# A change to a kernel

A Trainium2 kernel in raw Bass. Each change is traced through the code before it is run; then its result is given, and at the end why.

## The inputs

The reference program's inputs, by name, type and shape:

~~~text
x: float32 [12500, 64]
src: int32 [200000]
dst: int32 [200000]
edge_type_4: int32 [200000]
edge_weight: float32 [200000]
L0_gnn_W1: float32 [64, 64]
L0_gnn_b1: float32 [64]
L0_gnn_W2: float32 [64, 64]
L0_gnn_b2: float32 [64]
L1_gnn_W: float32 [4, 64, 64]
L1_gnn_b: float32 [4, 64]
L1_gnn_w_ih: float32 [192, 64]
L1_gnn_w_hh: float32 [192, 64]
L1_gnn_b_ih: float32 [192]
L1_gnn_b_hh: float32 [192]
L2_gnn_W1: float32 [64, 64]
L2_gnn_b1: float32 [64]
L2_gnn_W2: float32 [64, 64]
L2_gnn_b2: float32 [64]
L3_gnn_W: float32 [64, 128]
L3_gnn_b: float32 [64]
L3_gnn_gamma: float32 [64]
L3_gnn_beta: float32 [64]
~~~

## The kernel

This version passes the check below. Parts that the changes do not touch are left out, as marked.

~~~python
import math
from contextlib import ExitStack
import concourse.bass as bass
from concourse import mybir
F32 = mybir.dt.float32
I32 = mybir.dt.int32
BF16 = mybir.dt.bfloat16
ALU = mybir.AluOpType
ACT = mybir.ActivationFunctionType
AX_X = mybir.AxisListType.X
P = 128
N = 12500
E = 200000
D = 64
TYPES = 4
STEPS = 4
SLOPE = 0.3
EPS = 1e-5
CH = 2
NB = -(-N // P)
NBX = NB + 2 * CH
NCH = NB // CH
ROWS = -(-E // P)
VISITS = ROWS - 1 + NB
VT = -(-VISITS // P)
GRP = 10
HALF = GRP // 2
PITCH = D + 1
BANK = 512
GROUPS = VISITS // GRP
# ... lines 31 to 37 stand in the diff
IN_ROWS = [ROWS - ODD_BATCHES * GRP, ODD_BATCHES * GRP]
# ... lines 39 to 45 stand in the diff
for _n in range(EDGE):
    SUMS_AT.append(SUMS_AT[-1] + GROUPS + (SLOTS if _n in WRITES_SUMS else 0))
STAT_CH = 14
# ... lines 49 to 53 left out
S_MEAN, S_VAR, S_ROOT, S_SCALE, S_SHIFT, S_TMP = range(6)
# ... lines 55 to 60 left out
def gnn_kernel(nc, x, dst_rows, src_cols, type_cols, row_ends, batch_ends, L0_W1, L0_b1, L0_W2, L0_b2, L1_Wt, L1_b,
               L1_wih, L1_whh, L1_bih, L1_bhh, L2_W1, L2_b1, L2_W2, L2_b2, L3_Wt, L3_b, L3_gamma, L3_beta, out):
    def dram(name, shape, dt):
        return nc.dram_tensor(name, shape, dt).ap()
    tab_gin = dram("tab_gin", [P * NBX, D], F32)
# ... lines 66 to 71 stand in the diff
    with ExitStack() as ctx:
        def sb(name, shape, dt=F32):
            return ctx.enter_context(nc.sbuf_tensor(name, shape, dt))
        def sem(name):
            return ctx.enter_context(nc.semaphore(name))
        def sems(*names):
            return [sem(n) for n in names]
        def cut(t, at, shape):
            names = "abcd"[:len(shape)]
# ... lines 81 to 87 stand in the diff
        IDX = sb("IDX", [P, VT * P], I32)
        IDX4 = sb("IDX4", [P, VT * P], I32)
        LISTS = sb("LISTS", [P, GROUPS * LPG], I32)
        OH = sb("OH", [P, 2, GRP, P])
        TEMP = sb("TEMP", [P, 4736])
        ZERO = sb("ZERO", [1, BANK], BF16)
        CNT = sb("CNT", [P, NBX])
        DINV = sb("DINV", [P, NBX])
        SA = sb("SA", [P, NBX])
        SB = sb("SB", [P, NBX])
        IDENT = sb("IDENT", [P, P])
# ... lines 99 to 106 left out
        BJ = sb("BJ", [P, VT])
# ... lines 108 to 114 left out
        HITS = sb("HITS", [P, 2, NCH])
        DUE = sb("DUE", [P, 2])
# ... lines 117 to 123 stand in the diff
        BG3 = sb("BG3", [PITCH, CH * 4 * D], BF16)
        ONE16 = sb("ONE16", [PITCH, P], BF16)
        WT = sb("WT", [PITCH, TYPES * D])
        W01 = sb("W01", [D, D])
        B01 = sb("B01", [D, 1])
        W02 = sb("W02", [PITCH, D])
        W2 = sb("W2", [D, 2, D])
        W3 = sb("W3", [D, 2, D])
        W3A = sb("W3A", [D, D])
        BC = sb("BC", [P, 5, D])
        ST = sb("ST", [P, 6, D])
# ... lines 135 to 141 stand in the diff
            (0, GROUPS), (CHUNK_AT, SLOTS), (FREE_AT, BATCHES), (LAST_AT, 2), (APART_AT, SLOTS // 2)))
        PICK = cut(TEMP, 0, [2, CH, P])
        XG = cut(TEMP, 512, [2, CH * P])
        XT = cut(TEMP[0:PITCH, :], 1024, [2, CH * P])
        R1 = cut(TEMP[0:PITCH, :], 1536, [2, CH * P])
        RZ = cut(TEMP, 2048, [2, CH, P])
# ... lines 148 to 157 stand in the diff
        DL16 = OHf[:, VT * P:VT * P + VT * P // 2].bitcast(BF16).rearrange("p (g e) -> p g e", g=VT)
        DVIS = cut(TEMP, 0, [VT, P])
        LOW = RINGF[:, NB * D:NB * D + VT * P].bitcast(I32)
        BLK = TEMP[0:1, 0:VT * P].bitcast(I32)
# ... lines 162 to 164 left out
        AT = SLOT1
        OTS = cut(TEMP, 0, [2, GRP, P])
        DROW = TEMP[:, 2 * GRP * P:3 * GRP * P].bitcast(BF16).rearrange("p (h u e) -> p h u e", h=2, u=GRP)
# ... lines 168 to 183 stand in the diff
        ps_stat = bank(4)[:, 0:STAT]
        ps_lane = bank(7)[:, 0:1]
        ends_in, x_in, w_in, typ_in, more_in = sems("ends_in", "x_in", "w_in", "typ_in", "more_in")
        iota_done, vnum_set, dve_done, below, totals, rows_known, rows_in = sems(
            "iota_done", "vnum_set", "dve_done", "below", "totals", "rows_known", "rows_in")
        cols_done, turned, tabled, blk_out, blk_in, loc_set, dloc_cast, dloc_out, due_set, due_turned = sems(
            "cols_done", "turned", "tabled", "blk_out", "blk_in", "loc_set", "dloc_cast", "dloc_out", "due_set",
            "due_turned")
        centred, squared, varred, rooted, normed, idx_set, table_out = sems(
            "centred", "squared", "varred", "rooted", "normed", "idx_set", "table_out")
        pool_go, pe_go, dve_go, act_go = sems("pool_go", "pe_go", "dve_go", "act_go")
        weights_set, root_deg, more_clear, at_in = sems("weights_set", "root_deg", "more_clear", "at_in")
        rows_gated = sems("rows_gated0", "rows_gated1")
        rows_other = sems("rows_other0", "rows_other1")
        onehot = sems("onehot0", "onehot1")
        batch_in, ring_free, product, sums, table_ready = sems(
            "batch_in", "ring_free", "product", "sums", "table_ready")
# ... lines 201 to 210 stand in the diff
        e_turned, e_picked, e_joined, e_squared, e_times, e_scaled, e_onehot, e_acted, e_product, e_counted, e_added = (
            sem(f"e_{n}") for n in ("turned", "picked", "joined", "squared", "times", "scaled", "onehot",
                                    "acted", "product", "counted", "added"))
        result, stored = sems("result", "stored")
# ... lines 215 to 217 left out
        def positions(eng, span, *stages):
# ... lines 219 to 247 left out
        def later(v, least=1):
            return not isinstance(v, int) or v >= least
        def group_cols(t, g):
            return t[:, bass.ds(g * GRP, GRP)]
        def chunk_of(t, c):
            return t[:, bass.ds(c, CH), :]
        def by_block(table, width):
            return table.rearrange("(p b t) f -> p b (t f)", p=P, b=NBX, t=width // D)
# ... lines 256 to 262 stand in the diff
                     (W02[0:D, :], L0_W2), (W02[D:D + 1, :], L0_b2.rearrange("(a n) -> a n", a=1)),
                     (WT[0:D, :], L1_Wt), (WT[D:D + 1, :], L1_b),
                     (WG[0:D, 0:3 * D], L1_wih), (WG[D:P, 0:2 * D], L1_whh[:, 0:2 * D]),
                     (WG[D:P, 3 * D:4 * D], L1_whh[:, 2 * D:3 * D]),
# ... lines 267 to 336 left out
            sp.wait_ge(bn_ready, 1)
            def load_kept(g, h, i):
# ... lines 339 to 347 stand in the diff
            kw = dict(allow_small_or_imprecise_dtypes=True)
            nc.gpsimd.iota(IOTAR[:, :], [[1, P]], base=0, channel_multiplier=0, **kw).then_inc(iota_done, 1)
            nc.gpsimd.iota(VIS[:, :], [[P, VT]], base=0, channel_multiplier=1, **kw).then_inc(iota_done, 1)
            nc.gpsimd.iota(BND[:, :], [[P, NB]], base=P, channel_multiplier=0, **kw).then_inc(iota_done, 1)
            nc.gpsimd.iota(IOB[:, :], [[1, NB]], base=1, channel_multiplier=0, **kw).then_inc(iota_done, 1)
# ... lines 353 to 361 left out
            def gather(n, table, index, pitch):
                rows, turn = rows_of(n)
# ... lines 364 to 408 left out
        def _(act):
# ... lines 410 to 421 left out
            def no_groups(p):
                pass
            def copied(n, rows):
                def stage(s, odd, i, tail):
                    act.wait_ge(s_turned, n * SLOTS + s + 1)
                    if later(s, 2) or n:
                        act.wait_ge(s_gated, n * SLOTS + s - 1)
                    nc.scalar.copy(XG[0:rows, odd, :], ps_t[0:rows, :]).then_inc(s_copied, 1)
                return stage
            def copied2(n, func):
                def stage(s, odd, i, tail):
                    act.wait_ge(s_turned2, n * SLOTS + s + 1)
                    if later(s, 2) or n:
                        act.wait_ge(s_made, n * SLOTS + s - 1)
                    nc.scalar.activation(XT[0:D, odd, :], ps_t2[0:D, :], func).then_inc(s_copied2, 1)
                return stage
            def hidden(s, odd, i, tail):
# ... lines 439 to 460 stand in the diff
                    c = act.value_load(CHUNK[:, bass.ds(s, 1)], min_val=0, max_val=NB + CH)
                    act.wait_ge(done, turn * SLOTS + s + 1)
                    nc.scalar.dma_start(chunk_of(by_block(table, width), c),
                                        TW[:, odd, 0:CH * width].rearrange("p (c f) -> p c f", c=CH)
                                        ).then_inc(sent[odd], 16)
                return stage
            def typed(n):
                def stage(s, odd, i, tail):
                    act.wait_ge(s_made, n * SLOTS + s + 1)
                    if later(s, 2) or n:
# ... lines 471 to 487 stand in the diff
                act.wait_ge(rows[h], turn * (16 * IN_ROWS[h]) + count * 16)
                act.sem_inc(batch_in, 1)
            def square(g, h):
                act.wait_ge(e_joined, g + 1)
                nc.scalar.activation(JOINED[:, h, :, D:P], JOINED[:, h, :, 0:D], ACT.Square).then_inc(e_squared, 1)
# ... lines 493 to 505 left out
        def _(pe):
# ... lines 507 to 533 left out
            def products(n, width, slots, pitch):
                def group(p, h):
                    g, base = 2 * p + h, 2 * BANK * h
                    at = load_many(LOC, g, BANK + (HALF - 1) * PITCH)
                    rows = load_many(slots, g, (RING_ROWS - 1) * pitch)
                    needed = pe.value_load(LOC[:, bass.ds(g * LPG + GRP, 1)], min_val=1, max_val=BATCHES)
                    pe.wait_ge(onehot[h], n * SPAN + p + 1)
                    pe.sem_inc(pe_go, 1)
                    zero(base)
                    pe.wait_ge(batch_in, n * BATCHES + needed)
                    for u in range(GRP):
                        ins = accumulate(base, at[u], width, OH[:, h, u, :], RINGF[:, bass.ds(rows[u], width)])
                    ins.then_inc(product, 1)
                def span(p):
                    for h in range(2):
                        group(p, h)
                return span
            def turn(n, width):
                def stage(s, odd, i, tail):
                    pe.wait_ge(s_picked, n * SLOTS + s + 1)
                    pe.sem_inc(pe_go, 1)
                    pe.wait_ge(s_copied, n * SLOTS + s)
                    pe.sem_inc(pe_go, 1)
                    for k in range(CH):
                        ins = nc.tensor.transpose(ps_t[0:width, k * P:(k + 1) * P], PICK[:, odd, k, 0:width],
                                                  IDENT[:, :])
                    ins.then_inc(s_turned, 1)
                return stage
            def turn2(n):
                def stage(s, odd, i, tail):
                    pe.wait_ge(s_feat, n * SLOTS + s + 1)
                    pe.sem_inc(pe_go, 1)
                    pe.wait_ge(s_copied2, n * SLOTS + s)
                    pe.sem_inc(pe_go, 1)
                    for k in range(CH):
                        ins = nc.tensor.transpose(ps_t2[0:D, k * P:(k + 1) * P], NEXT[:, odd, k, :], IDENT[:, :])
                    ins.then_inc(s_turned2, 1)
                return stage
# ... lines 572 to 600 stand in the diff
            def make(n, out_, rows, weights, done, turn_):
                def stage(s, odd, i, tail):
                    pe.wait_ge(s_copied2, n * SLOTS + s + 1)
                    pe.sem_inc(pe_go, 1)
                    if later(s) or turn_:
                        pe.wait_ge(done, turn_ * SLOTS + s)
                        pe.sem_inc(pe_go, 1)
                    for k in range(CH):
                        ins = nc.tensor.matmul(out_[:, k, :], XT[0:rows, odd, k * P:(k + 1) * P], weights,
                                               start=True, stop=True)
                    ins.then_inc(s_made, 1)
                return stage
            pe.wait_ge(tabled, 2)
# ... lines 614 to 627 stand in the diff
                      (2, make(LAST, ps_vu, D, W3[:, :, :].rearrange("p a f -> p (a f)"), s_conv, 2)),
                      (1, turn2(LAST)))
# ... lines 630 to 632 left out
            def pick_u(g, h):
                at = load_many(AT, g, (NB - 1) * P)
# ... lines 635 to 637 left out
                for u in range(GRP):
                    ins = nc.tensor.matmul(ps_u[:, h, u // HALF, u % HALF, :], OTS[:, h, u, :],
                                           Af[:, D:][:, bass.ds(at[u], D)], start=True, stop=True)
                ins.then_inc(e_picked, 1)
            def total_group(g, h):
# ... lines 643 to 645 left out
                for u in range(GRP):
                    ins = nc.tensor.matmul(ps_stat[:, bass.ds(g, 1)], JOINED[:, h, u, :],
# ... lines 648 to 671 left out
        def _(dve):
            count = [0]
            def link(ins):
                count[0] += 1
                ins.then_inc(dve_done, 1)
                dve.wait_ge(dve_done, count[0])
# ... lines 678 to 696 left out
            V.tensor_reduce(CNTB[:, :], BELOW[:, :, :], AX_X, ALU.add).then_inc(below, 1)
            dve.wait_ge(totals, 1)
            link(V.tensor_tensor(TS[:, :], ps[:, 0:NB], IOB[:, :], ALU.add))
            for g in range(VT):
                link(V.tensor_scalar(CNTB[:, 0:NB - 1], TS[:, 0:NB - 1], VIS[:, g:g + 1], 0.0, ALU.is_le, ALU.add,
                                     accum_out=BJ[:, g:g + 1]))
            link(V.tensor_tensor(TJF[:, :], VIS[:, :], BJ[:, :], ALU.subtract))
            V.tensor_scalar(TJ[:, :], TJF[:, :], float(ROWS - 1), None, ALU.min).then_inc(rows_known, 1)
            link(V.tensor_scalar(BJ128[:, :], BJ[:, :], float(P), None, ALU.mult))
# ... lines 706 to 714 stand in the diff
            link(V.scalar_tensor_tensor(IDX[:, :], LOW, float(NBX), IDX[:, :], ALU.mult, ALU.add))
            V.scalar_tensor_tensor(IDX4[:, :], IDX[:, :], float(TYPES), IDX4[:, :], ALU.mult, ALU.add
                                   ).then_inc(idx_set, 1)
            dve.wait_ge(squared, 1)
            V.tensor_reduce(SA[:, 0:NB], SUMS, AX_X, ALU.add).then_inc(varred, 1)
            dve.wait_ge(rooted, 1)
            link(V.reciprocal(SB[:, 0:NB], SB[:, 0:NB]))
            V.scalar_tensor_tensor(FEAT, H, 0.0, over_f(SB), ALU.max, ALU.mult).then_inc(normed, 1)
            dve.wait_ge(rows_in, 16 * VT)
            for g in range(VT):
                ins = V.tensor_scalar(DVIS[:, g, :], EB[:, g, :], BJ128[:, g:g + 1], None, ALU.subtract)
# ... lines 726 to 837 left out
            def chunk(s):
                return dve.value_load(CHUNK[:, bass.ds(s, 1)], min_val=0, max_val=NB + CH)
            def sums_of(c):
                return chunk_of(A3, c)[:, :, 0:D]
            def feat_of(c):
                return chunk_of(A3, c)[:, :, D:P]
            def pick(n, clear):
                def stage(s, odd, i, tail):
                    c = chunk(s)
                    if later(s, 2) or n:
                        dve.wait_ge(s_turned, n * SLOTS + s - 1)
                        dve.sem_inc(dve_go, 1)
                    dve.wait_ge(sums, summed(n, s, tail))
                    dve.sem_inc(dve_go, 1)
                    width = D if n == GIN else P
                    V.tensor_copy(PICK[:, odd, :, 0:width], chunk_of(A3, c)[:, :, 0:width]).then_inc(s_picked, 1)
                    if clear:
                        dve.wait_ge(s_picked, n * SLOTS + s + 1)
# ... lines 856 to 925 stand in the diff
                    by = DINV[:, bass.ds(c, CH)].unsqueeze(2).broadcast_to([P, CH, D])
                    dve.wait_ge(s_made, n * SLOTS + s + 1)
                    dve.sem_inc(dve_go, 1)
                    dve.wait_ge(sent[odd], n * (8 * SLOTS) + i * 16)
                    dve.sem_inc(dve_go, 1)
                    dve.wait_ge(sums, SUMS_AT[n] + (GROUPS if tail else 2 * (s + lag) + 2) + s)
                    V.tensor_tensor(sums_of(c), ps_conv, by, ALU.mult).then_inc(sums, 1)
                    V.tensor_tensor(TW[:, odd, 0:CH * D].rearrange("p (c f) -> p c f", c=CH), ps_conv, by, ALU.mult
                                    ).then_inc(s_conv, 1)
                return stage
            def normal(c, to, k, ins_at):
                for b in range(CH):
                    ins = V.scalar_tensor_tensor(to[:, b:b + 1, :], A3[:, bass.ds(c + b, 1), 0:D],
                                                 DINV[:, bass.ds(c + b, 1)], ps_b[k].unsqueeze(1), ALU.mult, ALU.add)
                ins.then_inc(ins_at, 1)
            def conv_in(s, odd, i, tail):
                c = chunk(s)
                dve.wait_ge(sums, summed(CONV, s, tail))
                dve.sem_inc(dve_go, 1)
                dve.wait_ge(s_turned2, CONV * SLOTS + s - 1)
                dve.sem_inc(dve_go, 1)
# ... lines 947 to 962 stand in the diff
                dve.sem_inc(dve_go, 1)
# ... lines 964 to 982 stand in the diff
            V.scalar_tensor_tensor(MASK, DLOC[:, :], P - 0.5, MASK, ALU.is_lt, ALU.mult).then_inc(mask_set, 1)
            def turned_onehots(g, h, i):
                dve.wait_ge(drow_in[h], i * 16 + 16)
                if later(g, 2):
# ... lines 987 to 989 left out
            def load_rows(g):
                rows = []
                for q in range(QUADS):
                    _, regs = nc.values_load_multi_w_load_instructions(
                        SLOT[:, bass.ds(g * LPG + 4 * q, 4)], engines=[mybir.EngineType.DVE], min_val=0,
                        max_val=(RING_ROWS - 1) * D, skip_runtime_bounds_check_because="rows of the ring")
# ... lines 996 to 1051 left out
            def edge_add(g, h):
                into, _ = window(g)
# ... lines 1054 to 1066 left out
                edge_add(GROUPS - 2 + h, h)
            dve.wait_ge(e_added, GROUPS + 1)
# ... lines 1069 to 1075 stand in the diff
    from concourse.bass_utils import run_bass_kernel_spmd
    a = {k: np.asarray(v) for k, v in inputs.items()}
    xp = np.zeros((NBX * P, D), np.float32)
# ... lines 1079 to 1106 left out
~~~

## The check

Each version is built for the chip and then run in the instruction-level simulator with its race detector on. The run must end, and the outputs must be finite and agree with the reference within bounds. A version can fail by a data race, a semaphore race, a deadlock, NaN or inf, wrong values, a read of memory that it has not written, or a refusal by the build. The simulator fills memory that was never written with NaN and refuses most reads of bytes that still belong to an earlier tile.

## Change 1, to the kernel above

~~~diff
--- before.py
+++ after.py
@@ -31,7 +31,7 @@
 SPAN = GROUPS // 2
 SLOTS = SPAN + NCH
 PEEL = 6
-RING = 20
+RING = 30
 RING_ROWS = RING * GRP
 BATCHES = -(-ROWS // GRP)
 ODD_BATCHES = BATCHES // 2
@@ -39,7 +39,7 @@
 REACH = (GRP - 1 + NB - 1) // GRP + 1
 BY_GRP = (6554, 16)
 BY_SPAN = (3277, 16)
-BY_RING = (1311, 18)
+BY_RING = (874, 18)
 GIN, GATED, MIXED, CONV, LAST, EDGE = 0, (1, 2, 3), 4, 5, 6, 7
 WRITES_SUMS = {GIN: 0, 1: 0, 2: 0, 3: 0, MIXED: 4, CONV: 1}
 SUMS_AT = [1]
@@ -66,6 +66,8 @@
     tab_gated = [dram(f"tab_gated{i}", [P * NBX * TYPES, D], F32) for i in range(2)]
     tab_gcn = [dram(f"tab_gcn{i}", [P * NBX, D], F32) for i in range(2)]
     tab_edge = dram("tab_edge", [P * NBX, D], F32)
+    x_gin = dram("x_gin", [P, NBX, D], F32)
+    x_last = dram("x_last", [P, NBX, D], F32)
     kept = dram("kept", [P, VISITS, D], F32)
     blk_dram = dram("blk_dram", [VT, P], I32)
     dloc_dram = dram("dloc_dram", [VT * P, P], BF16)
@@ -81,7 +83,6 @@
             lens = dict(zip(names[1:], shape[1:]))
             return t[:, at:at + math.prod(shape)].rearrange(f"p ({' '.join(names)}) -> p {' '.join(names)}", **lens)
         ps = ctx.enter_context(nc.psum_tensor("ps", [P, 8 * BANK], F32))
-        X = sb("X", [P, NBX, D])
         RINGF = sb("RINGF", [P, RING_ROWS * PITCH])
         A = sb("A", [P, NBX * P])
         DLOC = sb("DLOC", [P, VT * P])
@@ -117,7 +118,8 @@
         LASTROW = sb("LASTROW", [P, BATCHES], I32)
         ONES = sb("ONES", [P, P])
         NONE = sb("NONE", [P, CH, D])
-        XS = sb("XS", [P, CH, D])
+        XS = sb("XS", [P, 2, CH, D])
+        XIN = sb("XIN", [P, 2, CH, D])
         EPSC = sb("EPSC", [P, 1])
         WG = sb("WG", [P, 4 * D])
         BG = sb("BG", [1, 2, 4 * D])
@@ -135,7 +137,7 @@
         Af = A[:, :]
         A3 = Af.rearrange("p (b f) -> p b f", f=P)
         SUMS, FEAT = A3[:, 0:NB, 0:D], A3[:, 0:NB, D:P]
-        H = cut(RINGF, 0, [NB, D])
+        H, X0 = cut(RINGF, 0, [NB, D]), cut(RINGF, NB * D + VT * P, [NB, D])
         RING1 = RINGF[:, :].rearrange("p (r f) -> p r f", f=PITCH)
         LOC, SLOT, SLOT1, MORE = (LISTS[32 * k:32 * k + 1, :] for k in range(4))
         FIRST, CHUNK, FREE, LASTS, APART = (MORE[:, at:at + n] for at, n in (
@@ -148,10 +150,10 @@
         NN = cut(TEMP, 2560, [2, CH, D])
         NEXT = cut(TEMP, 2816, [2, CH, D])
         DZ = cut(TEMP, 3072, [CH, D])
-        CEN = cut(TEMP, 3200, [CH, D])
-        SQ = cut(TEMP, 3328, [CH, D])
-        LN = cut(TEMP, 3456, [4, CH])
+        CEN = cut(TEMP, 3200, [2, CH, D])
+        SQ = cut(TEMP, 3456, [CH, D])
         TW = cut(TEMP, 3584, [2, CH * TYPES * D])
+        LN = cut(TEMP, 4608, [2, 4, CH])
         OHf = OH[:, :, :, :].rearrange("p a u e -> p (a u e)")
         BELOW = cut(TEMP, 0, [NB, VT])
         EB = OHf[:, 0:VT * P].bitcast(I32).rearrange("p (g e) -> p g e", g=VT)
@@ -168,16 +170,18 @@
         TOTAL = TEMP[:, 3 * GRP * P:3 * GRP * P + P]
         JOINED = OH
         LOADED, SCALED, ACTED = (cut(RINGF, k * 2 * GRP * D, [2, GRP, D]) for k in range(3))
+        X3 = cut(RINGF, 6 * GRP * D, [NB, D])
         def bank(k):
             return ps[:, k * BANK:(k + 1) * BANK]
         places = ps[:, 0:4 * BANK].rearrange("p (h a c) -> p h a c", h=2, a=2)
         ps_g = places[:, :, :, 0:HALF * PITCH].rearrange("p h a (u f) -> p h a u f", u=HALF)
         ps_u = places[:, :, :, 0:HALF * D].rearrange("p h a (u f) -> p h a u f", u=HALF)
         ps_ramp = [bank(2 * h)[:, BANK - P:BANK] for h in range(2)]
-        ps_t, ps_t2 = bank(4)[:, 0:CH * P], bank(6)[:, 0:CH * P]
-        ps_gate = bank(5).rearrange("p (c f) -> p c f", c=CH)
-        ps_hid, ps_x = bank(5)[0:D, 0:CH * P], bank(5)[:, CH * P:CH * P + CH * D].rearrange("p (c f) -> p c f", c=CH)
-        ps_b = [bank(4 + k)[:, 0:D] for k in range(2)]
+        ps_t, ps_t2 = bank(4)[:, 0:CH * P], bank(4)[:, CH * P:2 * CH * P]
+        ps_gate = [bank(5 + k).rearrange("p (c f) -> p c f", c=CH) for k in range(2)]
+        ps_hid = [bank(5 + k)[0:D, 0:CH * P] for k in range(2)]
+        ps_x = [bank(5 + k)[:, CH * P:CH * P + CH * D].rearrange("p (c f) -> p c f", c=CH) for k in range(2)]
+        ps_b = [bank(5 + k)[:, 0:D] for k in range(2)]
         ps_type = bank(7).rearrange("p (c f) -> p c f", c=CH)
         ps_conv = bank(7)[:, 0:CH * D].rearrange("p (c f) -> p c f", c=CH)
         ps_vu = bank(7)[:, 0:CH * P].rearrange("p (c f) -> p c f", c=CH)
@@ -201,10 +205,13 @@
         s_picked, s_turned, s_copied, s_gated = sems("s_picked", "s_turned", "s_copied", "s_gated")
         s_relu, s_hidden, s_sig, s_pre, s_tanh, s_mix = sems(
             "s_relu", "s_hidden", "s_sig", "s_pre", "s_tanh", "s_mix")
-        s_ln, s_cen, s_sq, s_root, s_feat = sems("s_ln", "s_cen", "s_sq", "s_root", "s_feat")
+        s_xs, s_sum, s_cen, s_sq, s_root, s_rstd, s_feat = sems(
+            "s_xs", "s_sum", "s_cen", "s_sq", "s_root", "s_rstd", "s_feat")
         s_turned2, s_copied2, s_made, s_typed, s_conv = sems(
             "s_turned2", "s_copied2", "s_made", "s_typed", "s_conv")
         sent = sems("sent0", "sent1")
+        x_come, x_out = sems("x_come0", "x_come1"), sems("x_out0", "x_out1")
+        x3_in = sem("x3_in")
         kept_out, kept_in, drow_in = (sems(f"{n}0", f"{n}1") for n in ("kept_out", "kept_in", "drow_in"))
         stat_wide, stat_sum, stat_var, stat_root, bn_ready, mask_set = sems(
             "stat_wide", "stat_sum", "stat_var", "stat_root", "bn_ready", "mask_set")
@@ -256,7 +263,7 @@
         @block.sync
         def _(sp):
             sp.dma_start(ENDS[:, :], row_ends).then_inc(ends_in, 16)
-            sp.dma_start(X[:, :, :], x).then_inc(x_in, 16)
+            sp.dma_start(X0, x[:, 0:NB, :]).then_inc(x_in, 16)
             sp.dma_start(IDX[:, :], src_cols).then_inc(typ_in, 16)
             sp.dma_start(IDX4[:, :], type_cols).then_inc(typ_in, 16)
             loads = [(W01[:, :], L0_W1), (B01[:, :], L0_b1.rearrange("(p a) -> p a", a=1)),
@@ -339,9 +346,12 @@
                 if later(g, 2):
                     sp.wait_ge(e_times, g - 1)
                 sp.dma_start(LOADED[:, h, :, :], kept[:, bass.ds(g * GRP, GRP), :]).then_inc(kept_in[h], 16)
+            for h in range(2):
+                sp.wait_ge(x_out[h], SLOTS * 16)
+            sp.dma_start(X3, x_last[:, 0:NB, :]).then_inc(x3_in, 16)
             groups_apart(sp, load_kept)
             sp.wait_ge(result, 1)
-            sp.dma_start(out, X[:, 0:NB, :]).then_inc(stored, 16)
+            sp.dma_start(out, X3).then_inc(stored, 16)
             sp.wait_ge(stored, 16)
         @block.gpsimd
         def _(pool):
@@ -439,22 +449,38 @@
                 act.wait_ge(s_gated, s + 1)
                 if later(s, 2):
                     act.wait_ge(s_hidden, s - 1)
-                nc.scalar.activation(R1[0:D, odd, :], ps_hid, ACT.Relu, bias=B01[:, 0:1]).then_inc(s_relu, 1)
+                nc.scalar.activation(R1[0:D, odd, :], ps_hid[odd], ACT.Relu, bias=B01[:, 0:1]).then_inc(s_relu, 1)
             def root(turn):
                 def stage(s, odd, i, tail):
                     act.wait_ge(s_cen, turn * SLOTS + s + 1)
                     for k in range(CH):
-                        nc.scalar.activation(SQ[:, k, :], CEN[:, k, :], ACT.Square, scale=0.125,
-                                             accum_out=LN[:, 1, k:k + 1]).then_inc(s_sq, 1)
+                        nc.scalar.activation(SQ[:, k, :], CEN[:, odd, k, :], ACT.Square, scale=0.125,
+                                             accum_out=LN[:, odd, 1, k:k + 1]).then_inc(s_sq, 1)
                     act.wait_ge(s_sq, (turn * SLOTS + s + 1) * CH)
-                    nc.scalar.activation(LN[:, 2, :], LN[:, 1, :], ACT.Sqrt, bias=EPSC[:, 0:1]).then_inc(s_root, 1)
+                    nc.scalar.activation(LN[:, odd, 2, :], LN[:, odd, 1, :], ACT.Sqrt, bias=EPSC[:, 0:1]).then_inc(s_root, 1)
                 return stage
             def gates(n):
                 def stage(s, odd, i, tail):
                     act.wait_ge(s_gated, n * SLOTS + s + 1)
-                    nc.scalar.activation(RZ[:, odd, :, :], ps_gate[:, :, 0:2 * D], ACT.Sigmoid).then_inc(s_sig, 1)
+                    nc.scalar.activation(RZ[:, odd, :, :], ps_gate[odd][:, :, 0:2 * D], ACT.Sigmoid).then_inc(s_sig, 1)
+                return stage
+            def bent(n):
+                def stage(s, odd, i, tail):
                     act.wait_ge(s_pre, ((n - 1) * SLOTS + s) * 2 + 2)
-                    nc.scalar.activation(ps_gate[:, :, 0:D], NN[:, odd, :, :], ACT.Tanh).then_inc(s_tanh, 1)
+                    nc.scalar.activation(ps_gate[odd][:, :, 0:D], NN[:, odd, :, :], ACT.Tanh).then_inc(s_tanh, 1)
+                return stage
+            def fetch(table, turn):
+                def stage(s, odd, i, tail):
+                    c = act.value_load(CHUNK[:, bass.ds(s, 1)], min_val=0, max_val=NB + CH)
+                    if later(s, 2) or turn:
+                        act.wait_ge(s_xs, turn * SLOTS + s - 1)
+                    nc.scalar.dma_start(XIN[:, odd, :, :], chunk_of(table, c)).then_inc(x_come[odd], 16)
+                return stage
+            def store(table, turn):
+                def stage(s, odd, i, tail):
+                    c = act.value_load(CHUNK[:, bass.ds(s, 1)], min_val=0, max_val=NB + CH)
+                    act.wait_ge(s_xs, turn * SLOTS + s + 1)
+                    nc.scalar.dma_start(chunk_of(table, c), XS[:, odd, :, :]).then_inc(x_out[odd], 16)
                 return stage
             def send(n, table, width, done, turn):
                 def stage(s, odd, i, tail):
@@ -471,17 +497,20 @@
                         act.wait_ge(sent[odd], n * (8 * SLOTS) + i * 16)
                     nc.scalar.copy(TW[:, odd, :], bank(7)).then_inc(s_typed, 1)
                 return stage
-            positions(act, no_groups, (1, hidden), (4, typed(GIN)), (0, copied(GIN, D)), (2, root(0)),
-                      (3, copied2(GIN, ACT.Copy)), (4, send(GIN, tab_gated[1], TYPES * D, s_typed, GIN)))
+            positions(act, no_groups, (0, fetch(x, 0)), (1, hidden), (0, copied(GIN, D)), (4, typed(GIN)),
+                      (4, send(GIN, tab_gated[1], TYPES * D, s_typed, GIN)), (3, copied2(GIN, ACT.Copy)), (2, root(0)),
+                      (2, store(x_gin, 0)))
             act.wait_ge(sums, SUMS_AT[1])
             nc.scalar.activation(SB[:, :], CNT[:, :], ACT.Sqrt, bias=ONES[:, 0:1]).then_inc(root_deg, 1)
             for n in GATED:
-                positions(act, no_groups, (1, gates(n)), (3, typed(n)), (0, copied(n, P)), (2, copied2(n, ACT.Copy)),
-                          (3, send(n, tab_gated[(n + 1) % 2], TYPES * D, s_typed, n)))
-            positions(act, no_groups, (1, gates(MIXED)), (0, copied(MIXED, P)), (2, root(1)),
-                      (3, copied2(MIXED, ACT.Copy)), (4, send(MIXED, tab_gcn[0], D, s_conv, 0)))
+                positions(act, no_groups, (1, gates(n)), (0, copied(n, P)), (1, bent(n)), (3, typed(n)),
+                          (3, send(n, tab_gated[(n + 1) % 2], TYPES * D, s_typed, n)), (2, copied2(n, ACT.Copy)))
+            for h in range(2):
+                act.wait_ge(x_out[h], SLOTS // 2 * 16)
+            positions(act, no_groups, (0, fetch(x_gin, 1)), (3, root(1)), (1, gates(MIXED)), (0, copied(MIXED, P)),
+                      (1, bent(MIXED)), (3, copied2(MIXED, ACT.Copy)), (4, send(MIXED, tab_gcn[0], D, s_conv, 0)))
             positions(act, no_groups, (0, copied2(CONV, ACT.Relu)), (1, send(CONV, tab_gcn[1], D, s_conv, 1)))
-            positions(act, no_groups, (0, root(2)), (1, copied2(LAST, ACT.Copy)),
+            positions(act, no_groups, (1, copied2(LAST, ACT.Copy)), (0, root(2)), (0, store(x_last, 2)),
                       (2, send(LAST, tab_edge, D, s_conv, 2)))
             rows, turn = rows_of(EDGE)
             def come(h, count):
@@ -572,29 +601,29 @@
             def hidden(s, odd, i, tail):
                 pe.wait_ge(s_copied, s + 1)
                 pe.sem_inc(pe_go, 1)
-                if later(s):
-                    pe.wait_ge(s_ln, s * 3 - 2)
-                    pe.sem_inc(pe_go, 1)
-                nc.tensor.matmul(ps_hid, W01[:, :], XG[0:D, odd, :], start=True, stop=True).then_inc(s_gated, 1)
+                nc.tensor.matmul(ps_hid[odd], W01[:, :], XG[0:D, odd, :], start=True, stop=True).then_inc(s_gated, 1)
             def mlp_out(s, odd, i, tail):
                 pe.wait_ge(s_relu, s + 1)
                 pe.sem_inc(pe_go, 1)
+                if later(s, 2):
+                    pe.wait_ge(s_xs, s - 1)
+                    pe.sem_inc(pe_go, 1)
                 for k in range(CH):
-                    ins = nc.tensor.matmul(ps_x[:, k, :], R1[:, odd, k * P:(k + 1) * P], W02[:, :], start=True,
+                    ins = nc.tensor.matmul(ps_x[odd][:, k, :], R1[:, odd, k * P:(k + 1) * P], W02[:, :], start=True,
                                            stop=True)
                 ins.then_inc(s_hidden, 1)
             def gates(n):
                 def stage(s, odd, i, tail):
                     pe.wait_ge(s_copied, n * SLOTS + s + 1)
                     pe.sem_inc(pe_go, 1)
-                    if n == MIXED and later(s):
-                        pe.wait_ge(s_ln, SLOTS * 3 + s * 3 - 2)
+                    if n == MIXED and later(s, 2):
+                        pe.wait_ge(s_xs, SLOTS + s - 1)
                     else:
-                        pe.wait_ge(s_feat, n * SLOTS + s)
+                        pe.wait_ge(s_feat, n * SLOTS if n == MIXED else n * SLOTS + s - 1)
                     pe.sem_inc(pe_go, 1)
-                    nc.tensor.matmul(bank(5), ONE16[:, :], BG3[:, :], start=True, stop=True)
+                    nc.tensor.matmul(bank(5 + odd), ONE16[:, :], BG3[:, :], start=True, stop=True)
                     for k in range(CH):
-                        ins = nc.tensor.matmul(ps_gate[:, k, :], XG[:, odd, k * P:(k + 1) * P], WG[:, :],
+                        ins = nc.tensor.matmul(ps_gate[odd][:, k, :], XG[:, odd, k * P:(k + 1) * P], WG[:, :],
                                                start=False, stop=False, skip_group_check=True)
                     ins.then_inc(s_gated, 1)
                 return stage
@@ -614,14 +643,13 @@
             pe.wait_ge(loc_set, 1)
             pe.wait_ge(w_in, 16 * LOADS)
             pe.wait_ge(weights_set, 1)
-            positions(pe, products(GIN, PITCH, SLOT1, PITCH), (2, mlp_out),
-                      (4, make(GIN, ps_type, PITCH, WT[:, :], s_typed, GIN)), (1, hidden), (0, turn(GIN, D)),
-                      (3, turn2(GIN)))
+            positions(pe, products(GIN, PITCH, SLOT1, PITCH), (2, mlp_out), (1, hidden), (0, turn(GIN, D)),
+                      (4, make(GIN, ps_type, PITCH, WT[:, :], s_typed, GIN)), (3, turn2(GIN)))
             for n in GATED:
-                positions(pe, products(n, D, SLOT, D), (3, make(n, ps_type, PITCH, WT[:, :], s_typed, n)),
-                          (1, gates(n)), (0, turn(n, P)), (2, turn2(n)))
-            positions(pe, products(MIXED, D, SLOT, D), (4, make(MIXED, ps_conv, D, W2[:, 0, :], s_conv, 0)),
-                      (1, gates(MIXED)), (0, turn(MIXED, P)), (3, turn2(MIXED)))
+                positions(pe, products(n, D, SLOT, D), (1, gates(n)), (0, turn(n, P)),
+                          (3, make(n, ps_type, PITCH, WT[:, :], s_typed, n)), (2, turn2(n)))
+            positions(pe, products(MIXED, D, SLOT, D), (1, gates(MIXED)), (0, turn(MIXED, P)),
+                      (4, make(MIXED, ps_conv, D, W2[:, 0, :], s_conv, 0)), (3, turn2(MIXED)))
             positions(pe, products(CONV, D, SLOT, D), (1, make(CONV, ps_conv, D, W2[:, 1, :], s_conv, 1)),
                       (0, turn2(CONV)))
             positions(pe, products(LAST, D, SLOT, D),
@@ -706,9 +734,9 @@
             def over_f(t):
                 return t[:, 0:NB].unsqueeze(2).broadcast_to([P, NB, D])
             dve.wait_ge(x_in, 16)
-            link(V.tensor_reduce(SA[:, 0:NB], X[:, 0:NB, :], AX_X, ALU.add))
+            link(V.tensor_reduce(SA[:, 0:NB], X0, AX_X, ALU.add))
             link(V.tensor_scalar(SA[:, 0:NB], SA[:, 0:NB], -1.0 / D, None, ALU.mult))
-            V.tensor_tensor(H, X[:, 0:NB, :], over_f(SA), ALU.add).then_inc(centred, 1)
+            V.tensor_tensor(H, X0, over_f(SA), ALU.add).then_inc(centred, 1)
             dve.wait_ge(typ_in, 32)
             V.tensor_scalar(LOW, IDX[:, :], P - 1, None, ALU.bitwise_and)
             link(V.tensor_scalar(IDX[:, :], IDX[:, :], 7, None, ALU.arith_shift_right))
@@ -856,70 +884,77 @@
                         dve.sem_inc(dve_go, 1)
                         V.tensor_copy(sums_of(c), NONE[:, :, :]).then_inc(sums, 1)
                 return stage
-            def centre(turn, s, xs):
-                at = (turn * SLOTS + s) * 3
-                dve.wait_ge(s_ln, at + 1)
+            def centre(turn, s, odd):
+                at = turn * SLOTS + s
+                dve.wait_ge(s_xs, at + 1)
+                V.tensor_reduce(LN[:, odd, 0, :], XS[:, odd, :, :], AX_X, ALU.add).then_inc(s_sum, 1)
+                dve.wait_ge(s_sum, at + 1)
+                V.scalar_tensor_tensor(CEN[:, odd, :, :], LN[:, odd, 0, :].unsqueeze(2).broadcast_to([P, CH, D]),
+                                       -1.0 / D, XS[:, odd, :, :], ALU.mult, ALU.add).then_inc(s_cen, 1)
+            def scaled(n, turn, feat):
+                def stage(s, odd, i, tail):
+                    into = feat_of(chunk(s)) if feat else None
+                    dve.wait_ge(s_root, turn * SLOTS + s + 1)
+                    V.reciprocal(LN[:, odd, 3, :], LN[:, odd, 2, :]).then_inc(s_rstd, 1)
+                    dve.wait_ge(s_rstd, turn * SLOTS + s + 1)
+                    dve.sem_inc(dve_go, 1)
+                    by = LN[:, odd, 3, :].unsqueeze(2).broadcast_to([P, CH, D])
+                    if feat:
+                        V.scalar_tensor_tensor(into, CEN[:, odd, :, :], 0.0, by, ALU.max, ALU.mult)
+                    if later(s, 2) or n:
+                        dve.wait_ge(s_turned2, n * SLOTS + s - 1)
+                        dve.sem_inc(dve_go, 1)
+                    V.scalar_tensor_tensor(NEXT[:, odd, :, :], CEN[:, odd, :, :], 0.0, by, ALU.max, ALU.mult
+                                           ).then_inc(s_feat, 1)
+                return stage
+            def after_mlp(s, odd, i, tail):
+                dve.wait_ge(s_hidden, s + 1)
                 dve.sem_inc(dve_go, 1)
-                V.tensor_copy(xs, XS[:, :, :])
-                V.tensor_reduce(LN[:, 0, :], XS[:, :, :], AX_X, ALU.add).then_inc(s_ln, 1)
-                dve.wait_ge(s_ln, at + 2)
-                V.scalar_tensor_tensor(CEN, LN[:, 0, :].unsqueeze(2).broadcast_to([P, CH, D]), -1.0 / D, XS[:, :, :],
-                                       ALU.mult, ALU.add).then_inc(s_cen, 1)
-            def scaled(n, turn, s, odd, feat):
-                dve.wait_ge(s_root, turn * SLOTS + s + 1)
-                V.reciprocal(LN[:, 3, :], LN[:, 2, :]).then_inc(s_ln, 1)
-                dve.wait_ge(s_ln, (turn * SLOTS + s) * 3 + 3)
-                by = LN[:, 3, :].unsqueeze(2).broadcast_to([P, CH, D])
-                if feat is not None:
-                    V.scalar_tensor_tensor(feat, CEN, 0.0, by, ALU.max, ALU.mult)
-                if later(s, 2) or n:
+                if later(s, 2):
+                    dve.wait_ge(x_out[odd], i * 16)
+                    dve.sem_inc(dve_go, 1)
+                dve.wait_ge(x_come[odd], i * 16 + 16)
+                V.scalar_tensor_tensor(XS[:, odd, :, :], ps_x[odd], 0.0, XIN[:, odd, :, :], ALU.max, ALU.add
+                                       ).then_inc(s_xs, 1)
+                centre(0, s, odd)
+            def pre(n):
+                def stage(s, odd, i, tail):
+                    at = ((n - 1) * SLOTS + s) * 2
+                    dve.wait_ge(s_sig, (n - 1) * SLOTS + s + 1)
+                    V.tensor_tensor(NN[:, odd, :, :], RZ[:, odd, :, 0:D], ps_gate[odd][:, :, 3 * D:4 * D], ALU.mult
+                                    ).then_inc(s_pre, 1)
+                    dve.wait_ge(s_pre, at + 1)
+                    V.tensor_tensor(NN[:, odd, :, :], NN[:, odd, :, :], ps_gate[odd][:, :, 2 * D:3 * D], ALU.add
+                                    ).then_inc(s_pre, 1)
+                return stage
+            def mixed(n, s, odd, feat, at):
+                gate = ps_gate[odd]
+                dve.wait_ge(s_tanh, (n - 1) * SLOTS + s + 1)
+                V.tensor_tensor(gate[:, :, D:2 * D], feat, gate[:, :, 0:D], ALU.subtract).then_inc(s_mix, 1)
+                dve.wait_ge(s_mix, at + 1)
+                V.tensor_tensor(DZ, gate[:, :, D:2 * D], RZ[:, odd, :, D:2 * D], ALU.mult).then_inc(s_mix, 1)
+                dve.wait_ge(s_mix, at + 2)
+            def mix(n):
+                def stage(s, odd, i, tail):
+                    feat = feat_of(chunk(s))
+                    mixed(n, s, odd, feat, ((n - 1) * SLOTS + s) * 2)
+                    V.tensor_tensor(feat, DZ, ps_gate[odd][:, :, 0:D], ALU.add)
                     dve.wait_ge(s_turned2, n * SLOTS + s - 1)
                     dve.sem_inc(dve_go, 1)
-                V.scalar_tensor_tensor(NEXT[:, odd, :, :], CEN, 0.0, by, ALU.max, ALU.mult).then_inc(s_feat, 1)
-            def after_mlp(s, odd, i, tail):
-                c = chunk(s)
-                xs = chunk_of(X, c)
-                dve.wait_ge(s_hidden, s + 1)
-                V.scalar_tensor_tensor(XS[:, :, :], ps_x, 0.0, xs, ALU.max, ALU.add).then_inc(s_ln, 1)
-                centre(0, s, xs)
-                scaled(GIN, 0, s, odd, feat_of(c))
-            def pre(n):
-                def stage(s, odd, i, tail):
-                    at = ((n - 1) * SLOTS + s) * 2
-                    dve.wait_ge(s_sig, (n - 1) * SLOTS + s + 1)
-                    V.tensor_tensor(NN[:, odd, :, :], RZ[:, odd, :, 0:D], ps_gate[:, :, 3 * D:4 * D], ALU.mult
-                                    ).then_inc(s_pre, 1)
-                    dve.wait_ge(s_pre, at + 1)
-                    V.tensor_tensor(NN[:, odd, :, :], NN[:, odd, :, :], ps_gate[:, :, 2 * D:3 * D], ALU.add
-                                    ).then_inc(s_pre, 1)
-                return stage
-            def mixed(n, s, odd, feat, at):
-                dve.wait_ge(s_tanh, (n - 1) * SLOTS + s + 1)
-                V.tensor_tensor(ps_gate[:, :, D:2 * D], feat, ps_gate[:, :, 0:D], ALU.subtract).then_inc(s_mix, 1)
-                dve.wait_ge(s_mix, at + 1)
-                V.tensor_tensor(DZ, ps_gate[:, :, D:2 * D], RZ[:, odd, :, D:2 * D], ALU.mult).then_inc(s_mix, 1)
-                dve.wait_ge(s_mix, at + 2)
-            def mix(n):
-                def stage(s, odd, i, tail):
-                    feat = feat_of(chunk(s))
-                    mixed(n, s, odd, feat, ((n - 1) * SLOTS + s) * 2)
-                    V.tensor_tensor(feat, DZ, ps_gate[:, :, 0:D], ALU.add)
-                    dve.wait_ge(s_turned2, n * SLOTS + s - 1)
-                    dve.sem_inc(dve_go, 1)
-                    V.tensor_tensor(NEXT[:, odd, :, :], DZ, ps_gate[:, :, 0:D], ALU.add).then_inc(s_feat, 1)
+                    V.tensor_tensor(NEXT[:, odd, :, :], DZ, ps_gate[odd][:, :, 0:D], ALU.add).then_inc(s_feat, 1)
                 return stage
             def mix_last(s, odd, i, tail):
-                c = chunk(s)
-                xs, at = chunk_of(X, c), STEPS * SLOTS * 2 - SLOTS * 2 + s * 3
-                mixed(MIXED, s, odd, feat_of(c), at)
-                V.tensor_tensor(CEN, DZ, ps_gate[:, :, 0:D], ALU.add).then_inc(s_mix, 1)
+                feat, at = feat_of(chunk(s)), (STEPS - 1) * SLOTS * 2 + s * 3
+                mixed(MIXED, s, odd, feat, at)
+                V.tensor_tensor(CEN[:, odd, :, :], DZ, ps_gate[odd][:, :, 0:D], ALU.add).then_inc(s_mix, 1)
                 dve.wait_ge(s_mix, at + 3)
-                V.tensor_tensor(XS[:, :, :], xs, CEN, ALU.add).then_inc(s_ln, 1)
-                centre(1, s, xs)
-            def scale_last(n, turn):
-                def stage(s, odd, i, tail):
-                    scaled(n, turn, s, odd, None)
-                return stage
+                dve.sem_inc(dve_go, 1)
+                dve.wait_ge(x_come[odd], SLOTS // 2 * 16 + i * 16 + 16)
+                V.tensor_tensor(XS[:, odd, :, :], XIN[:, odd, :, :], CEN[:, odd, :, :], ALU.add).then_inc(s_xs, 1)
+                centre(1, s, odd)
+                dve.wait_ge(s_cen, SLOTS + s + 1)
+                dve.sem_inc(dve_go, 1)
+                V.tensor_copy(feat, XS[:, odd, :, :])
             def convolved(n, turn, lag):
                 def stage(s, odd, i, tail):
                     c = chunk(s)
@@ -947,16 +982,17 @@
                 normal(c, NEXT[:, odd, :, :], 0, s_feat)
             def last_in(s, odd, i, tail):
                 c = chunk(s)
-                xs, at = chunk_of(X, c), (STEPS - 1) * SLOTS * 2 + SLOTS * 3 + s
+                at = (STEPS - 1) * SLOTS * 2 + SLOTS * 3 + s
                 dve.wait_ge(sums, summed(LAST, s, tail))
                 dve.sem_inc(dve_go, 1)
-                dve.wait_ge(s_feat, LAST * SLOTS + s)
+                dve.wait_ge(s_feat, LAST * SLOTS + s - 1)
                 dve.sem_inc(dve_go, 1)
-                normal(c, CEN, 1, s_mix)
+                normal(c, CEN[:, odd, :, :], 1, s_mix)
                 dve.wait_ge(s_mix, at + 1)
-                V.tensor_tensor(XS[:, :, :], xs, CEN, ALU.add).then_inc(s_ln, 1)
-                centre(2, s, xs)
-                scaled(LAST, 2, s, odd, None)
+                dve.sem_inc(dve_go, 1)
+                dve.wait_ge(x_out[odd], SLOTS // 2 * 16 + i * 16)
+                V.tensor_tensor(XS[:, odd, :, :], feat_of(c), CEN[:, odd, :, :], ALU.add).then_inc(s_xs, 1)
+                centre(2, s, odd)
             def edge_out(s, odd, i, tail):
                 c = chunk(s)
                 dve.wait_ge(s_made, LAST * SLOTS + s + 1)
@@ -964,19 +1000,19 @@
                 dve.wait_ge(sent[odd], LAST * (8 * SLOTS) + i * 16)
                 V.tensor_copy(TW[:, odd, 0:CH * D].rearrange("p (c f) -> p c f", c=CH), ps_vu[:, :, 0:D])
                 V.tensor_copy(feat_of(c), ps_vu[:, :, D:P]).then_inc(s_conv, 1)
-            positions(dve, sum_edges(GIN), (0, pick(GIN, True)), (2, after_mlp))
+            positions(dve, sum_edges(GIN), (0, pick(GIN, True)), (3, scaled(GIN, 0, True)), (2, after_mlp))
             for n in GATED:
                 dve.wait_ge(s_feat, n * SLOTS)
                 positions(dve, sum_edges(n), (0, pick(n, True)), (2, mix(n)), (1, pre(n)))
             dve.wait_ge(s_feat, MIXED * SLOTS)
             dve.wait_ge(root_deg, 1)
             link(V.reciprocal(DINV[:, :], SB[:, :]))
-            positions(dve, sum_edges(MIXED), (0, pick(MIXED, False)), (2, mix_last), (1, pre(MIXED)),
-                      (2, scale_last(MIXED, 1)), (4, convolved(MIXED, 0, 4)))
+            positions(dve, sum_edges(MIXED), (0, pick(MIXED, False)), (3, scaled(MIXED, 1, False)), (2, mix_last),
+                      (1, pre(MIXED)), (4, convolved(MIXED, 0, 4)))
             for k in range(2):
                 link(V.tensor_copy(ps_b[k], BC[:, k, :]))
             positions(dve, sum_edges(CONV), (0, conv_in), (1, convolved(CONV, 1, 1)))
-            positions(dve, sum_edges(LAST), (0, last_in), (2, edge_out))
+            positions(dve, sum_edges(LAST), (1, scaled(LAST, 2, False)), (0, last_in), (2, edge_out))
             dve.wait_ge(s_conv, 3 * SLOTS)
             V.tensor_copy(ps_lane, VIS[:, 0:1])
             link(V.tensor_scalar(MASK, DLOC[:, :], 0.0, None, ALU.is_ge))
@@ -1069,7 +1105,8 @@
             link(V.tensor_scalar(CNT[:, :], CNT[:, :], 1.0, None, ALU.max))
             link(V.reciprocal(CNT[:, :], CNT[:, :]))
             link(V.tensor_tensor(SUMS, SUMS, over_f(CNT), ALU.mult))
-            V.tensor_tensor(X[:, 0:NB, :], X[:, 0:NB, :], SUMS, ALU.add).then_inc(result, 1)
+            dve.wait_ge(x3_in, 16)
+            V.tensor_tensor(X3, X3, SUMS, ALU.add).then_inc(result, 1)
 def kernel(**inputs):
     import numpy as np
     import concourse.bacc as bacc
~~~

### Trace

1. The diff, hunk by hunk.
 - `RING` 20 to 30, so `RING_ROWS` is 300; `BY_RING` becomes (874, 18).
 - DRAM tables `x_gin` and `x_last` are new; the SBUF tensor `X` goes. `XS` gets two halves and `XIN` is new.
 - `X0` and `X3` are views of `RINGF`. `CEN` and `LN` get two halves, and `SQ` and `LN` move in `TEMP`.
 - `ps_t` and `ps_t2` share bank 4. `ps_gate`, `ps_hid` and `ps_x` alternate over banks 5 and 6; `ps_b` moves to 5 and 6.
 - `s_ln` is split into `s_xs`, `s_sum` and `s_rstd`. `x_come`, `x_out` and `x3_in` are new.
 - SP loads `X0` and `X3` and stores `X3`.
 - ACT gets `bent`, `fetch` and `store`, and new stage orders.
 - PE loses the `s_ln` wait in `hidden`, gains an `s_xs` wait in `mlp_out`, and has new orders.
 - DVE splits `scaled` out at its own lags, and `mix_last`, `last_in` and the final add are rewritten.

2. Constants. NB=98, NBX=102, VISITS=1660, GROUPS=166, SPAN=83, NCH=49, SLOTS=132. For division by 300, 874·300 = 262200, which is 56 above 2^18. At x=300k−1 the quotient stays right while 56k < 874, so up to k=15. Rows stay below 1700. Closed.

3. Space. `RINGF` grows by 26000 bytes, `XS` by 512 and `XIN` by 1024, while `X` gives back 26112. The net is +1424 bytes. The printed tensors, with `LPG` taken as 12, add up to about 204656 bytes against about 212,800. Some fifteen declarations and `LPG` are left out, so the total cannot be formed. It stays a small risk.

4. Views. `H` is 0..6272, `LOW` 6272..7936 and `X0` 7936..14208, inside 19500. `LN` at 4608 needs 16 elements, and `TW` ends at 3584+1024 = 4608. `SQ` is 3456..3584. `X3` starts at 3840, where `ACTED` ends, and is loaded after `bn_ready`, once the first edge pass has used the ring. `x_out` totals 66·16 per half and pass, so `SLOTS * 16` = 2112 is reached after two passes. All of these close.

5. Does PE `hidden(s)` still wait for the DVE read of `ps_x` of slot s−2 in the same bank? It waits for `s_copied` ≥ s+1. On ACT, `fetch(s)` stands before `copied(s)` and waits `s_xs` ≥ s−1, so slot s−2 has been read. The order holds transitively. `mlp_out(s)` has its own wait, `s_xs` ≥ s−1. Closed.

6. Bank 4. At GIN position p, PE runs `turn(p)`, `make(p-4)`, `turn2(p-3)`. ACT runs `copied(p)` after `s_turned` p+1, reading bank 4 columns 0:256. `turn2(p-3)` writes columns 256:512 and waits for `s_feat` p−2 and `s_copied2` p−3. `s_feat` of slot p−3 rests on `root(p-3)`, at ACT position p−1. None of these comes after `copied(p)`. The Trainium skill's PSUM page says disjoint columns of one bank and quadrant still collide between engines. So an overlap is possible. The two matmuls of `make` usually leave time for the copy to finish, so whether it is met depends on timing. Left open as a possible race.

7. The meaning of the stage number. `(4, convolved(MIXED, 0, 4))` passes its lag and waits for `2 * (s + lag) + 2` groups, so at position p a stage handles slot p−lag. Stages run in listed order.

8. GIN for a cycle. At position p, ACT `fetch(p)` waits `s_xs` ≥ p−1, from `after_mlp(p-2)` at DVE position p. Before it, DVE runs `scaled(p-3)`, which needs `s_root` p−2 from ACT `root(p-3)`. In GIN root has lag 2, so that ran at ACT position p−1. `after_mlp(p-2)` needs `mlp_out(p-2)`, whose relu ran at ACT position p−1. No cycle.

9. GATED for a cycle. ACT runs `gates(p-1)`, `copied(p)`, `bent(p-1)`. DVE runs `pick(p)`, `mix(p-2)`, which needs `s_tanh` from ACT position p−1, and then `pre(p-1)`, which needs `s_sig` from this position's `gates`. `bent` follows. No cycle.

10. MIXED for the same question. The ACT order is `(0, fetch(x_gin, 1)), (3, root(1)), (1, gates(MIXED)), ...`, and the DVE order is `(0, pick(MIXED, False)), (3, scaled(MIXED, 1, False)), (2, mix_last), (1, pre(MIXED))`. Root now has lag 3.
 - Position 0: `fetch(0)` has `turn` 1 and waits `s_xs` ≥ 132+0−1 = 131, which holds.
 - Position 1: `fetch(1)` waits for 132, which GIN gave. `gates(0)` and `bent(0)` run and give `s_tanh` for slot 0.
 - Position 2: `fetch(2)` waits for 133. DVE `mix_last(0)` at position 2 gives it, with no `scaled` in front since its slot would be −1. It then passes.
 - Position 3: `fetch(3)` waits `s_xs` ≥ 132+3−1 = 134. That is the increment of `mix_last(1)`, at DVE position 3. DVE first runs `scaled(0)`, whose line is `dve.wait_ge(s_root, turn * SLOTS + s + 1)` = 133. `s_root` stands at 132 after GIN. The 133rd increment is ACT `root(1)` for slot 0, at ACT position 3, behind `fetch(3)`.

11. Can anything break that cycle? `s_root` is incremented only by ACT root stages, and `s_xs` only by `after_mlp`, `mix_last` and `last_in`. The MIXED root of slot 0 is issued nowhere else. `later(3, 2)` is true, so the fetch wait is emitted. ACT waits for DVE and DVE for ACT, whatever the timing. PE soon stops too, and slot 3 is never copied.

12. Remaining places. In LAST, DVE runs `scaled(p-1)` before `last_in(p)`, while ACT `root(2)` has lag 0, so slot p−1's root ran one position earlier. No cycle. `CHUNK` is now read by `fetch` at ACT position 0; the lines that gate it on ACT are left out, so nothing is concluded.

13. Weighing. The cycle in MIXED at position 3 holds on every schedule: ACT in `fetch(3)` waiting for 134, DVE in `scaled(0)` waiting for `s_root` 133. The bank 4 sharing of step 6 lies earlier in the run but depends on timing or on how strictly a bank conflict is judged, so it ranks second. The forecast is a deadlock, with a PSUM bank race as the alternative.

Verdict before the run: it deadlocks (chance of passing: 4 in 100).

### Result

The version failed with a data race.

~~~text
PsumBankConflict: PSUM bank conflict (core 0): Activation READ(ps) and the earlier PE WRITE(ps) both use PSUM bank 4, partitions 0-31, and nothing orders them: the earlier instruction is PE instruction #130 and engine Activation is only synchronized with PE instructions through #128.
Prior Instruction I-48418 :  PE Matmult out=[dt.float32@ps_set+2432:[[4096, 64], [1, 128]]] in=[dt.float32@IDENT_set:[[128, 128], [1, 128]], dt.float32@TEMP_set+2880:[[4736, 128], [1, 64]]] start_tensor_calc=True stop_tensor_calc=True is_transpose=True tile_size=(128, 64) tile_position=(0, 0)  update:S[s_turned2]++1
Current Instruction I-43285 : ACT TensorCopy wait:S[s_gated]>=2 out=[dt.float32@TEMP_set+768:[[4736, 64], [1, 256]]] in=[dt.float32@ps_set+2048:[[4096, 64], [1, 256]]]  update:S[s_copied]++1
~~~

## Trying a fix

Step 6 found it. `ps+2432`, read from `TEMP+2880`, is `turn2(GIN)` slot 0; `TEMP+768` under `s_gated>=2` is `copied` slot 3. Both directions of sharing bank 4 need ordering, in GATED and MIXED too. Step 10's separate cycle is mended by placing `root(1)` before `fetch`.

~~~diff
--- before.py
+++ after.py
@@ -508,5 +508,5 @@
             for h in range(2):
                 act.wait_ge(x_out[h], SLOTS // 2 * 16)
-            positions(act, no_groups, (0, fetch(x_gin, 1)), (3, root(1)), (1, gates(MIXED)), (0, copied(MIXED, P)),
+            positions(act, no_groups, (3, root(1)), (0, fetch(x_gin, 1)), (1, gates(MIXED)), (0, copied(MIXED, P)),
                       (1, bent(MIXED)), (3, copied2(MIXED, ACT.Copy)), (4, send(MIXED, tab_gcn[0], D, s_conv, 0)))
             positions(act, no_groups, (0, copied2(CONV, ACT.Relu)), (1, send(CONV, tab_gcn[1], D, s_conv, 1)))
@@ -582,4 +582,8 @@
                     pe.wait_ge(s_picked, n * SLOTS + s + 1)
                     pe.sem_inc(pe_go, 1)
+                    lag = 2 if n in GATED else 3
+                    if later(s, lag + 1) or n:
+                        pe.wait_ge(s_copied2, n * SLOTS + s - lag)
+                        pe.sem_inc(pe_go, 1)
                     pe.wait_ge(s_copied, n * SLOTS + s)
                     pe.sem_inc(pe_go, 1)
@@ -588,4 +592,9 @@
                                                   IDENT[:, :])
                     ins.then_inc(s_turned, 1)
+                return stage
+            def settle(n):
+                def stage(s, odd, i, tail):
+                    pe.wait_ge(s_copied, n * SLOTS + s + 1)
+                    pe.sem_inc(pe_go, 1)
                 return stage
             def turn2(n):
@@ -645,10 +654,10 @@
             pe.wait_ge(weights_set, 1)
             positions(pe, products(GIN, PITCH, SLOT1, PITCH), (2, mlp_out), (1, hidden), (0, turn(GIN, D)),
-                      (4, make(GIN, ps_type, PITCH, WT[:, :], s_typed, GIN)), (3, turn2(GIN)))
+                      (4, make(GIN, ps_type, PITCH, WT[:, :], s_typed, GIN)), (0, settle(GIN)), (3, turn2(GIN)))
             for n in GATED:
                 positions(pe, products(n, D, SLOT, D), (1, gates(n)), (0, turn(n, P)),
-                          (3, make(n, ps_type, PITCH, WT[:, :], s_typed, n)), (2, turn2(n)))
+                          (3, make(n, ps_type, PITCH, WT[:, :], s_typed, n)), (0, settle(n)), (2, turn2(n)))
             positions(pe, products(MIXED, D, SLOT, D), (1, gates(MIXED)), (0, turn(MIXED, P)),
-                      (4, make(MIXED, ps_conv, D, W2[:, 0, :], s_conv, 0)), (3, turn2(MIXED)))
+                      (4, make(MIXED, ps_conv, D, W2[:, 0, :], s_conv, 0)), (0, settle(MIXED)), (3, turn2(MIXED)))
             positions(pe, products(CONV, D, SLOT, D), (1, make(CONV, ps_conv, D, W2[:, 1, :], s_conv, 1)),
                       (0, turn2(CONV)))
~~~

At each position bank 4 now passes through `turn`, `copied`, `turn2`, `copied2` in that order, and the next `turn` waits for the last. ACT already issues its two copies in that order, so the new waits should close no cycle. `settle` has lag 0, so it asks for no count beyond the pass. In MIXED, `root(1)` no longer stands behind `fetch`. The left-out `positions` and a later fault not yet reached by the run remain the risks. Chance of passing: 77 in 100.

The patched version passed the check.

The run confirms that bank 4 is ordered in both directions under the checker; the patched version was not run on a chip. The patch cures the fault. It gives up the overlap of `turn2` with the copy of a later slot, and of `turn` with an earlier slot's `copied2`. No run tested the `root(1)` hunk alone, so the cycle it removes stays a reading of the code. No further place to mend shows.

## Why change 1 failed

Before the change `ps_t` lay in bank 4 and `ps_t2` in bank 6, so separate banks kept the two pairs apart without a wait. The deciding rule is the checker's: engines that share a bank and partitions need an order. The Trainium skill's PSUM page backs it: overlapping accesses to one bank and quadrant raise an error and reads mostly return wrong data, disjoint columns included. A chip would be harmed whenever the two overlap.

The trace in hindsight. Step 6 found the very pair and showed that no wait orders it. It then said "The two matmuls of `make` usually leave time" and left the pair as timing-dependent. At position 3 `make` has lag 4 and no slot to handle, so nothing stands between `turn(3)` and `turn2(0)`. The message asks for synchronization, not for overlap in time, and GIN runs before MIXED. Step 13 should therefore have ranked this first.

Step 6 also missed the opposite pair: `turn(p)` waits for `s_copied` from the previous position, while `copied2` of slot p−4 comes later on ACT in that same previous position and still reads bank 4.

The cycle of steps 10 and 11 follows from the printed lines if the left-out `positions` runs the stages in listed order, with the stage number as the lag. It was never reached, because the failing run stopped in GIN. The patched version does not have it, since `root(1)` now comes before `fetch(x_gin, 1)`.

To carry over. When two PSUM views are moved into one bank, check for every two accesses by different engines to the same bank and the same 32-partition quadrant, reads and writes alike, that waits order them, even at disjoint columns. In a loop this holds in both directions: the later access of one slot against the earlier one of another. An unordered pair in an early pass outranks a certain deadlock in a later one.
